# A change to a kernel

A Trainium2 kernel in raw Bass. Each change is traced through the code before it is run; then its result is given, and at the end why.

## The inputs

The reference program's inputs, by name, type and shape:

~~~text
x: float32 [4, 256, 256]
ctx_512: float32 [4, 256, 64]
L0_xattn_Wq: float32 [64, 64]
L0_xattn_Wk: float32 [64, 64]
L0_xattn_gamma_raw: float32 []
L0_ffn_router_w: float32 [8, 256]
L0_ffn_gate_w: float32 [8, 688, 256]
L0_ffn_up_w: float32 [8, 688, 256]
L0_ffn_down_w: float32 [8, 256, 688]
~~~

## The kernel

This version passes the check below. Parts that the changes do not touch are left out, as marked.

~~~python
import concourse.bass as bass
from concourse import mybir
from contextlib import ExitStack
F32 = mybir.dt.float32
F32R = mybir.dt.float32r
F16 = mybir.dt.float16
I32 = mybir.dt.int32
U32 = mybir.dt.uint32
ALU = mybir.AluOpType
ACT = mybir.ActivationFunctionType
AX = mybir.AxisListType
P = 128
B, N, D = 4, 256, 64
H = 256
TOK = B * N
NT = TOK // P
# ... lines 17 to 19 left out
E, F = 8, 688
KC = H // P
FCH = F // 2
FB = (F + P - 1) // P
FREST = F - (FB - 1) * P
GU_COLS = 2 * KC * F
W_COLS = GU_COLS + FB * H
MAXT = TOK // P
EPS = 1e-5
LOWEST = -3.4e38
SKIP = 4096.0
ROW = H + E
# ... lines 32 to 44 stand in the diff
        self.xg = [sb(f"xg{name}{i}", [P, ROW], F32) for i in range(gather_slots)]
        self.xt_hi = sb(f"xt_hi{name}", [P, KC, P], F32R)
        self.xt_lo = sb(f"xt_lo{name}", [P, KC, P], F32R)
        self.h = sb(f"h{name}", [P, FB * P], F32)
        self.y = sb(f"y{name}", [P, H], F32)
        self.from_rows = [sb(f"from_rows{name}{i}", [P, 1], U32) for i in range(gather_slots)]
        self.to_rows = sb(f"to_rows{name}", [P, 1], U32)
        self.gathered = [sem(f"gathered{name}{i}") for i in range(gather_slots)]
        self.from_listed = sem(f"from_listed{name}")
        self.to_listed = sem(f"to_listed{name}")
        self.x_transposed = sem(f"x_transposed{name}")
        self.x_hi_ready = sem(f"x_hi_ready{name}")
        self.x_ready = sem(f"x_ready{name}")
        self.gu_done = [sem(f"gu_done{name}{c}") for c in range(2)]
        self.silu_ready = [sem(f"silu_ready{name}{c}") for c in range(2)]
        self.h_ready = [sem(f"h_ready{name}{c}") for c in range(2)]
        self.h_transposed = [sem(f"h_transposed{name}{c}") for c in range(2)]
        self.ht_hi_ready = [sem(f"ht_hi_ready{name}{c}") for c in range(2)]
# ... lines 63 to 72 stand in the diff
    out_view = out.rearrange("b (r p) d -> p (b r) d", p=P)
    out_rows = out.rearrange("b n d -> (b n) d")
    scratch_view = scratch.rearrange("(j p) d -> p j d", p=P)
    ctx = ExitStack()
    with ctx:
        def sb(name, shape, dt):
            return ctx.enter_context(nc.sbuf_tensor(name, shape, dt))
        def sem(name):
            return ctx.enter_context(nc.semaphore(name))
        ps = ctx.enter_context(nc.psum_tensor("ps", [P, 8, 512], F32))
        xs = sb("xs", [P, NT, H], F32)
        x2 = sb("x2", [P, NT, H], F32)
        xn = sb("xn", [P, NT, ROW], F32)
        ctx_sb = sb("ctx_sb", [D, TOK], F32)
        wq_sb = sb("wq_sb", [D, D], F32)
        wk_sb = sb("wk_sb", [D, D], F32)
        qT = sb("qT", [D, TOK], F32)
        kT = sb("kT", [D, TOK], F32)
# ... lines 91 to 121 left out
        iota_hi = sb("iota_hi", [P, E * MAXT], F32)
        id1 = sb("id1", [P, NT], F32)
        lim = sb("lim", [P, MAXT], F32)
# ... lines 125 to 128 left out
        idxf = sb("idxf", [P, B, 2, TPB], F32)
        onehot = sb("onehot", [P, B, 2, TPB, E], F32)
        picked = sb("picked", [P, NT, E], F16)
        before = sb("before", [P, NT + 1, E], F16)
# ... lines 133 to 135 left out
        rank_i = sb("rank_i", [P, 2, TPB], I32)
        lo_i = sb("lo_i", [P, 2, TPB], I32)
        hi_i = sb("hi_i", [P, 2, TPB], I32)
        lo_f = sb("lo_f", [P, 2, TPB], F32)
        hi_f = sb("hi_f", [P, 2, TPB], F32)
        oh_lo = sb("oh_lo", [P, 2, TPB, P], F16)
        oh_hi = sb("oh_hi", [P, 2, TPB, E * MAXT], F16)
        id_hi = sb("id_hi", [P, 2, TPB, E * MAXT], F16)
        idm = sb("idm", [P, E * MAXT], F32)
        pad = sb("pad", [P, E * MAXT], F32)
        gather_ids = sb("gather_ids", [P, E * MAXT], U32)
        scatter_ids = sb("scatter_ids", [P, MAXT + E * MAXT], U32)
        counts = sb("counts", [P, E], F32)
        over = sb("over", [P, E, MAXT - 2], F32)
# ... lines 150 to 157 stand in the diff
        silu = [sb(f"silu{c}", [P, FCH], F32) for c in range(2)]
        ht_hi = sb("ht_hi", [P, FB, P], F32R)
        ht_lo = sb("ht_lo", [P, FB, P], F32R)
        A = TileClass("A", sb, sem, 2)
        Bc = TileClass("B", sb, sem, 2)
        C = TileClass("C", sb, sem, 1)
        x_loaded, ctx_loaded, small_loaded = sem("x_loaded"), sem("ctx_loaded"), sem("small_loaded")
        raw_loaded = [sem(f"raw_loaded{i}") for i in range(2)]
        w_hi_ready = [sem(f"w_hi_ready{i}") for i in range(2)]
        w_lo_gu = [sem(f"w_lo_gu{i}") for i in range(2)]
        w_lo_d = [sem(f"w_lo_d{i}") for i in range(2)]
        const_step, const_ready = sem("const_step"), sem("const_ready")
        cleared = sem("cleared")
        waits_passed = sem("waits_passed")
        proj_done, qk_ready = sem("proj_done"), sem("qk_ready")
        sim_done, sim_copied, sig_ready = sem("sim_done"), sem("sim_copied"), sem("sig_ready")
        gamma_ready, gamma_parts = sem("gamma_ready"), sem("gamma_parts")
        stats1_ready, ln1_ready, base_ready = sem("stats1_ready"), sem("ln1_ready"), sem("base_ready")
        pool_step, dve_step = sem("pool_step"), sem("dve_step")
        att_ready, sum_done, x2_ready = sem("att_ready"), sem("sum_done"), sem("x2_ready")
        stats2_ready, ln2_ready, xn_ready = sem("stats2_ready"), sem("ln2_ready"), sem("xn_ready")
        xnt_done, xnt_ready, logits_done = sem("xnt_done"), sem("xnt_ready"), sem("logits_done")
        diff_ready, prob_ready, row_ready = sem("diff_ready"), sem("prob_ready"), sem("row_ready")
# ... lines 181 to 186 stand in the diff
        def own_instruction(eng):
            eng.sem_inc(waits_passed, 1)
# ... lines 189 to 196 stand in the diff
                sp.dma_start(raw[slot][:, 0:KC * F], gate[e]).then_inc(raw_loaded[slot], 16)
                sp.dma_start(raw[slot][:, KC * F:GU_COLS], up[e]).then_inc(raw_loaded[slot], 16)
                sp.dma_start(raw[slot][:, GU_COLS:W_COLS - H], down[e]).then_inc(raw_loaded[slot], 16)
                sp.dma_start(raw[slot][0:FREST, W_COLS - H:W_COLS], down_rest[e]).then_inc(raw_loaded[slot], 16)
            sp.dma_start(ctx_sb[:], ctxT).then_inc(ctx_loaded, 16)
            sp.dma_start(wq_sb[:], wqT).then_inc(ctx_loaded, 16)
            sp.dma_start(wk_sb[:], wkT).then_inc(ctx_loaded, 16)
            sp.dma_start(xs[:], x_view).then_inc(x_loaded, 16)
            sp.dma_start(gam[:], gamma.partition_broadcast(P)).then_inc(small_loaded, 16)
            sp.dma_start(rw[:], routerT).then_inc(small_loaded, 16)
# ... lines 207 to 216 stand in the diff
                for s in range(2):
                    sp.wait_ge(w_lo_gu[s], 4 * q + 4)
                    sp.wait_ge(w_lo_d[s], 2 * q + 2)
                    e = 2 * q + s + 2
                    for dst, src in ((raw[s][:, 0:KC * F], gate), (raw[s][:, KC * F:GU_COLS], up),
                                     (raw[s][:, GU_COLS:W_COLS - H], down),
                                     (raw[s][0:FREST, W_COLS - H:W_COLS], down_rest)):
                        sp.dma_start(dst, src[bass.ds(e, 1)].rearrange("a p c -> p (a c)"))\
                          .then_inc(raw_loaded[s], 16)
        @block.tensor
        def _(pe):
# ... lines 228 to 233 left out
            for b in range(B):
# ... lines 235 to 240 left out
            for b in range(B):
                pe.wait_ge(att_ready, TPB * (b + 1))
                if b:
                    pe.wait_ge(x2_ready, b)
                for r in range(TPB):
                    o = ps[:, SUM, r * N:(r + 1) * N]
                    nc.tensor.matmul(o, ident[:], att[:, b * TPB + r, :], start=True, stop=False)
                    for c in range(TPB):
                        last = nc.tensor.matmul(ps[:, SUM, r * N + c * P:r * N + (c + 1) * P],
                                                att[:, b * TPB + c, r * P:(r + 1) * P], ident[:],
                                                start=False, stop=(c == TPB - 1))
                last.then_inc(sum_done, 1)
# ... lines 253 to 255 left out
                for r in range(TPB):
                    for k in range(KC):
                        last = nc.tensor.transpose(ps[:, XNT, (r * KC + k) * P:(r * KC + k + 1) * P],
                                                   xn[:, b * TPB + r, k * P:(k + 1) * P], ident[:])
                last.then_inc(xnt_done, 1)
# ... lines 261 to 263 left out
                for r in range(TPB):
                    for k in range(KC):
                        last = nc.tensor.matmul(ps[:, LOG, r * E:(r + 1) * E], xnT[:, r, k, :], rw[:, k, :],
                                                start=(k == 0), stop=(k == KC - 1))
                last.then_inc(logits_done, 1)
                pe.wait_ge(picked_ready, b + 1)
                j = slice(b * TPB, (b + 1) * TPB)
                o = ps[:, LOG, 64:64 + TPB * E]
                nc.tensor.matmul(o, earlier[:], picked[:, j, :].rearrange("p j e -> p (j e)"), start=True, stop=False)
                nc.tensor.matmul(o, ones_h[:], before[:, j, :].rearrange("p j e -> p (j e)"),
                                 start=False, stop=True).then_inc(rank_done, 1)
                if b == B - 1:
                    nc.tensor.matmul(ps[:, LOG, 128:128 + E], ones_h[:], before[:, NT, :],
                                     start=True, stop=True).then_inc(counts_done, 1)
                pe.wait_ge(ids_in_ready, b + 1)
                for c in range(2):
                    for r in range(TPB):
                        last = nc.tensor.matmul(ps[:, IDS, 0:E * MAXT], oh_lo[:, c, r, :], id_hi[:, c, r, :],
# ... lines 282 to 288 stand in the diff
                    last = nc.tensor.transpose(ps[:, XB, k * P:(k + 1) * P], t.xg[slot][:, k * P:(k + 1) * P], ident[:])
# ... lines 290 to 296 stand in the diff
                        hi_w, lo_w = w_hi[s][:, lo:lo + FCH], w_lo[s][:, lo:lo + FCH]
                        o = ps[:, bank, 0:FCH]
                        nc.tensor.matmul(o, t.xt_hi[:, k, :], hi_w, start=(k == 0), stop=False)
                        nc.tensor.matmul(o, t.xt_hi[:, k, :], lo_w, start=False, stop=False)
                        last = nc.tensor.matmul(o, t.xt_lo[:, k, :], hi_w, start=False, stop=(k == KC - 1))
# ... lines 302 to 308 stand in the diff
                    last.then_inc(t.h_transposed[i], 1)
            def down_product(t, n, s):
# ... lines 311 to 319 stand in the diff
                    nc.tensor.matmul(o, ht_hi[:, f, :], lo_w, start=False, stop=False)
                    last = nc.tensor.matmul(o, ht_lo[:, f, :], hi_w, start=False, stop=(f == FB - 1))
# ... lines 322 to 395 stand in the diff
            x_transpose(A, 0, 0, 1)
            with pe.Fori(0, E // 2 - 1) as q:
                expert(q, 0, False)
                expert(q, 1, False)
# ... lines 400 to 408 stand in the diff
            act.wait_ge(proj_done, 4)
            for half in range(2):
                nc.scalar.activation(qT[:, half * 512:(half + 1) * 512], ps[0:D, 4 + half, :], ACT.Copy,
                                     scale=1.0 / 16.0).then_inc(qk_ready, 1)
                nc.scalar.activation(kT[:, half * 512:(half + 1) * 512], ps[0:D, 6 + half, :], ACT.Copy)\
                  .then_inc(qk_ready, 1)
            for b in range(B):
                j = slice(b * TPB, (b + 1) * TPB)
                act.wait_ge(sim_done, TPB * (b + 1))
                nc.scalar.activation(sim[:, j, :], ps[:, SIM[b], :].rearrange("p (r n) -> p r n", r=TPB),
                                     ACT.Copy).then_inc(sim_copied, 1)
            act.wait_ge(small_loaded, 32)
            nc.scalar.activation(g_full[:], gam[:], ACT.Sigmoid).then_inc(gamma_ready, 1)
            for b in range(B):
# ... lines 423 to 432 left out
            for b in range(B):
                act.wait_ge(ln2_ready, b + 1)
                for r in range(TPB):
                    j = b * TPB + r
                    nc.scalar.activation(xn[:, j, 0:H], x2[:, j, :], ACT.Identity, scale=rstd2[:, j:j + 1],
                                         bias=nmr2[:, j:j + 1]).then_inc(xn_ready, 1)
                act.wait_ge(xnt_done, b + 1)
                if b:
                    act.wait_ge(logits_done, b)
                nc.scalar.activation(xnT[:], ps[:, XNT, :].rearrange("p (r k t) -> p r k t", r=TPB, k=KC), ACT.Copy)\
                  .then_inc(xnt_ready, 1)
                act.wait_ge(diff_ready, b + 1)
                js = slice(b * TPB, (b + 1) * TPB)
# ... lines 446 to 484 stand in the diff
                if s == 0:
                    with act.If(q > 0):
                        ht_high(Bc, e - 1)
                else:
                    ht_high(Bc, e - 1)
# ... lines 490 to 513 stand in the diff
                expert(q, 1, False)
            expert(E // 2 - 1, 0, False)
            expert(E // 2 - 1, 1, True)
            ht_high(Bc, E - 1)
        @block.vector
        def _(dve):
            steps = [0]
            def step(ins):
                steps[0] += 1
                ins.then_inc(dve_step, 1)
# ... lines 524 to 526 left out
            for t in (A, Bc, C):
# ... lines 528 to 561 left out
            def residual(b):
# ... lines 563 to 566 left out
                nc.vector.scalar_tensor_tensor(x2[:, j, :], ps[:, SUM, :].rearrange("p (r n) -> p r n", r=TPB),
                                               g_half[:, 0:1], xs[:, j, :], ALU.mult, ALU.add).then_inc(x2_ready, 1)
                dve.wait_ge(x2_ready, b + 1)
                for r in range(TPB):
                    nc.vector.bn_stats(stats[:, b * TPB + r, :], x2[:, b * TPB + r, :]).then_inc(dve_step, 1)
# ... lines 572 to 575 left out
            def pick(b):
# ... lines 577 to 593 left out
                step(nc.vector.tensor_tensor(picked[:, j, :], onehot[:, b, 0], onehot[:, b, 1], ALU.add))
                for r in range(TPB):
                    t = b * TPB + r
                    ins = nc.vector.tensor_tensor(before[:, t + 1, :], before[:, t, :], picked[:, t, :], ALU.add)
# ... lines 598 to 605 left out
                nc.vector.tensor_tensor(xn[:, j, H:ROW], wsel[:, 0], wsel[:, 1], ALU.add).then_inc(row_ready, 1)
            def place(b):
# ... lines 608 to 614 left out
                step(nc.vector.tensor_reduce(rank[:], rsel[:], AX.X, ALU.add))
# ... lines 616 to 621 left out
                nc.vector.scalar_tensor_tensor(hi_f[:], idxf[:, b], float(MAXT), hi_i[:], ALU.mult, ALU.add)\
# ... lines 623 to 625 left out
                bl, bh = [P, 2, TPB, P], [P, 2, TPB, E * MAXT]
# ... lines 627 to 633 left out
            for b in range(B):
# ... lines 635 to 642 left out
            residual(B - 1)
            pick(B - 1)
            dve.wait_ge(counts_done, 1)
            step(nc.vector.tensor_copy(counts[:], ps[:, LOG, 128:128 + E]))
            bc = [P, E, MAXT - 2]
            step(nc.vector.tensor_tensor(over[:], counts[:, :, None].to_broadcast(bc),
                                         lim[:, None, 2:MAXT].to_broadcast(bc), ALU.is_gt))
            step(nc.vector.tensor_reduce(extra[:], over[:], AX.X, ALU.add))
            step(nc.vector.memset(extra_before[:, 0:1], 0.0))
            for e in range(1, E):
                step(nc.vector.tensor_tensor(extra_before[:, e:e + 1], extra_before[:, e - 1:e], extra[:, e - 1:e],
                                             ALU.add))
            step(nc.vector.tensor_scalar(extra_serial[:], extra[:], -1.0, 0.0, ALU.add, ALU.max))
# ... lines 656 to 662 stand in the diff
            nc.vector.tensor_scalar(pad[:], ps[:, IDS, 0:E * MAXT], 0.0, SKIP, ALU.is_equal, ALU.mult)\
              .then_inc(dve_step, 1)
            steps[0] += 2
# ... lines 666 to 698 stand in the diff
                    for i in pieces:
                        dve.wait_ge(w_hi_ready[1 - s], len(PIECES) * (q + s) + i + 1)
# ... lines 701 to 714 stand in the diff
                    with dve.If(q > 0):
# ... lines 716 to 754 stand in the diff
                expert(q, 1, False)
# ... lines 756 to 762 stand in the diff
            def step(ins):
                steps[0] += 1
                ins.then_inc(pool_step, 1)
                pool.wait_ge(pool_step, steps[0])
            nc.gpsimd.memset(ones_f[:], 1.0).then_inc(const_step, 1)
            nc.gpsimd.memset(ones_h[:], 1.0).then_inc(const_step, 1)
            nc.gpsimd.memset(minus_half[:], -0.5).then_inc(const_step, 1)
            pool.wait_ge(const_step, 3)
            nc.gpsimd.affine_select(out=ident[:], in_=ones_f[:], compare_op=ALU.is_equal, fill=0.0, base=0,
                                    pattern=[[-1, P]], channel_multiplier=1).then_inc(const_step, 1)
# ... lines 773 to 777 left out
            nc.gpsimd.iota(iota_hi[:], pattern=[[1, E * MAXT]], base=0, channel_multiplier=0, **imprecise)\
              .then_inc(const_step, 1)
            nc.gpsimd.iota(id1[:], pattern=[[P, NT]], base=1, channel_multiplier=1, **imprecise).then_inc(const_step, 1)
            nc.gpsimd.iota(lim[:], pattern=[[P, MAXT]], base=0, channel_multiplier=0, **imprecise).then_inc(const_step, 1)
            pool.wait_ge(const_step, 10)
            pool.sem_inc(const_ready, 1)
            pool.wait_ge(gamma_ready, 1)
            nc.gpsimd.tensor_scalar(g_half[:], g_full[:], 0.5, 0.0, ALU.mult, ALU.add).then_inc(gamma_parts, 1)
            nc.gpsimd.tensor_scalar(g_rest[:], g_full[:], -1.0, 1.0, ALU.mult, ALU.add).then_inc(gamma_parts, 1)
            nc.gpsimd.tensor_scalar(g_neg[:], g_full[:], 1.0, -1.0, ALU.mult, ALU.add).then_inc(gamma_parts, 1)
            pool.wait_ge(stats1_ready, NT)
            pool.wait_ge(gamma_parts, 3)
            step(nc.gpsimd.tensor_scalar(ve[:], mv1[:, :, 1], 1.0, EPS, ALU.mult, ALU.add))
            step(nc.gpsimd.tensor_tensor(rstd[:], ve[:], minus_half[:], ALU.pow))
            nc.gpsimd.tensor_scalar(ln_scale[:], rstd[:], g_rest[:, 0:1], 1.0, ALU.mult, ALU.add).then_inc(ln1_ready, 1)
            step(nc.gpsimd.tensor_tensor(lnb[:], rstd[:], mv1[:, :, 0], ALU.mult))
            nc.gpsimd.tensor_scalar(ln_bias[:], lnb[:], g_neg[:, 0:1], 0.0, ALU.mult, ALU.add).then_inc(ln1_ready, 1)
            def split_lo(slot, uses, i):
                pool.wait_ge(w_hi_ready[slot], len(PIECES) * uses + i + 1)
                nc.gpsimd.tensor_tensor(piece(w_lo[slot], i), piece(raw[slot], i), piece(w_hi[slot], i).bitcast(F32),
                                        ALU.subtract).then_inc((w_lo_gu if i < len(GU_PIECES) else w_lo_d)[slot], 1)
            for b in range(B):
                j = slice(b * TPB, (b + 1) * TPB)
                pool.wait_ge(stats2_ready, TPB * (b + 1))
                step(nc.gpsimd.tensor_scalar(ve2[:, j], mv2[:, j, 1], 1.0, EPS, ALU.mult, ALU.add))
# ... lines 803 to 808 stand in the diff
            def gather(t, n, e, tile, slot):
# ... lines 810 to 894 stand in the diff
    from concourse import mybir as my
    from concourse.bass_utils import run_bass_kernel_spmd as run
    a = {k: np.asarray(v) for k, v in inputs.items()}
    e, f, h = a["L0_ffn_gate_w"].shape
    kc = h // 128
    whole = f // 128 * 128
    down_t = a["L0_ffn_down_w"].transpose(0, 2, 1)
    def contraction_first(w):
        return w.reshape(e, f, kc, 128).transpose(0, 3, 2, 1).reshape(e, 128, kc * f)
    laid_out = {
# ... lines 905 to 924 left out
~~~

## The check

Each version is built for the chip and then run in the instruction-level simulator with its race detector on. The run must end, and the outputs must be finite and agree with the reference within bounds. A version can fail by a data race, a semaphore race, a deadlock, NaN or inf, wrong values, a read of memory that it has not written, or a refusal by the build. The simulator fills memory that was never written with NaN and refuses most reads of bytes that still belong to an earlier tile.

## Change 1, to the kernel above

~~~diff
--- before.py
+++ after.py
@@ -32,13 +32,13 @@
 GU_PIECES = [(i * F, F) for i in range(2 * KC)]
 D_PIECES = [(GU_COLS + i * (FB * H // 2), FB * H // 2) for i in range(2)]
 PIECES = GU_PIECES + D_PIECES
-POOL_PIECES = (3, 5)
-DVE_PIECES = (0, 1, 2, 4)
 SIM = [0, 1, 2, 3]
 SUM, XNT, LOG, IDS = 4, 5, 6, 7
 GB, UB = [0, 2], [1, 3]
 TB = [4, 6]
 XB, YB = 5, 7
+def after(tiles):
+    return tiles + 1
 class TileClass:
     def __init__(self, name, sb, sem, gather_slots):
         self.name = name
@@ -63,10 +63,11 @@
         self.ht_ready = [sem(f"ht_ready{name}{c}") for c in range(2)]
         self.down_done = sem(f"down_done{name}")
         self.y_ready = sem(f"y_ready{name}")
-        self.scattered = [sem(f"scattered{name}{i}") for i in range(gather_slots)]
-    def wait_scattered_before(self, eng, q, s, back=0):
-        slot, tiles = {-1: (s, q + 1), 0: (1 - s, q + s), 1: (s, q)}[back]
-        eng.wait_ge(self.scattered[slot], 16 * tiles)
+    def start_counts(self, eng):
+        for s in (self.from_listed, self.to_listed, self.x_transposed, self.x_hi_ready, self.x_ready, *self.gu_done,
+                  *self.silu_ready, *self.h_ready, *self.h_transposed, *self.ht_hi_ready, *self.ht_ready,
+                  self.down_done, self.y_ready):
+            eng.sem_inc(s, 1)
 def xattn_moe_kernel(nc, x, ctxT, wqT, wkT, gamma, routerT, gate, up, down, down_rest, out):
     scratch = nc.dram_tensor("xn_rows", (TOK, ROW), F32, kind="Internal").ap()
     x_view = x.rearrange("b (r p) d -> p (b r) d", p=P)
@@ -150,8 +151,8 @@
         extra = sb("extra", [P, E], F32)
         extra_serial = sb("extra_serial", [P, E], F32)
         extra_before = sb("extra_before", [P, E], F32)
-        ctl = sb("ctl", [P, 4, E], I32)
-        EXTRA, SO_FAR, SERIAL, PIPED = range(4)
+        ctl = sb("ctl", [P, 3, E], I32)
+        EXTRA, SO_FAR, SERIAL = range(3)
         raw = [sb(f"raw{i}", [P, W_COLS], F32) for i in range(2)]
         w_hi = [sb(f"w_hi{i}", [P, W_COLS], F32R) for i in range(2)]
         w_lo = [sb(f"w_lo{i}", [P, W_COLS], F32R) for i in range(2)]
@@ -181,6 +182,7 @@
         picked_ready, rank_done, ids_in_ready = sem("picked_ready"), sem("rank_done"), sem("ids_in_ready")
         ids_done, counts_done, lists_ready = sem("ids_done"), sem("counts_done"), sem("lists_ready")
         x2_stored, rows_stored = sem("x2_stored"), sem("rows_stored")
+        landed = sem("landed")
         block = ctx.enter_context(nc.Block())
         def piece(w, i):
             return w[:, PIECES[i][0]:PIECES[i][0] + PIECES[i][1]]
@@ -189,8 +191,7 @@
         def load_control(eng, e):
             at = slice(e, e + 1) if isinstance(e, int) else bass.ds(e, 1)
             return [eng.value_load(ctl[0:1, row, at], min_val=0, max_val=top)
-                    for row, top in ((EXTRA, MAXT - 2), (SO_FAR, 2 * TOK // P), (SERIAL, MAXT - 3),
-                                     (PIPED, 2 * TOK // P))]
+                    for row, top in ((EXTRA, MAXT - 2), (SO_FAR, 2 * TOK // P), (SERIAL, MAXT - 3))]
         @block.sync
         def _(sp):
             def load_expert(e, slot):
@@ -207,10 +208,13 @@
             sp.wait_ge(cleared, 2)
             load_expert(0, 0)
             load_expert(1, 1)
+            for t in (A, Bc, C):
+                t.start_counts(sp)
             for b in range(B):
                 j = slice(b * TPB, (b + 1) * TPB)
-                sp.wait_ge(x2_ready, b + 1)
-                sp.dma_start(out_view[:, j, :], x2[:, j, :]).then_inc(x2_stored, 16)
+                if b < B - 1:
+                    sp.wait_ge(x2_ready, b + 1)
+                    sp.dma_start(out_view[:, j, :], x2[:, j, :]).then_inc(x2_stored, 16)
                 sp.wait_ge(row_ready, b + 1)
                 sp.dma_start(scratch_view[:, j, :], xn[:, j, :]).then_inc(rows_stored, 16)
             with sp.Fori(0, E // 2 - 1) as q:
@@ -282,7 +286,7 @@
                                                 start=(b == 0 and c == 0 and r == 0),
                                                 stop=(b == B - 1 and c == 1 and r == TPB - 1))
                 last.then_inc(ids_done, 1)
-            pe.wait_ge(lists_ready, 6)
+            pe.wait_ge(lists_ready, 5)
             def x_transpose(t, n, slot, gathers):
                 pe.wait_ge(t.gathered[slot], 16 * gathers)
                 for k in range(KC):
@@ -290,7 +294,7 @@
                 last.then_inc(t.x_transposed, 1)
             def gate_up(t, n, c, s):
                 if c == 0:
-                    pe.wait_ge(t.x_ready, n + 1)
+                    pe.wait_ge(t.x_ready, after(n + 1))
                 for bank, m in ((GB[c], 0), (UB[c], 1)):
                     for k in range(KC):
                         lo = (m * KC + k) * F + c * FCH
@@ -302,7 +306,7 @@
                 last.then_inc(t.gu_done[c], 1)
             def h_transpose(t, n):
                 for i, blocks in enumerate((range(0, 4), range(4, FB))):
-                    pe.wait_ge(t.h_ready[1 - i], n + 1)
+                    pe.wait_ge(t.h_ready[1 - i], after(n + 1))
                     for f in blocks:
                         last = nc.tensor.transpose(ps[:, TB[i], (f % 4) * P:(f % 4 + 1) * P],
                                                    t.h[:, f * P:(f + 1) * P], ident[:])
@@ -311,9 +315,9 @@
                 o = ps[:, YB, 0:H]
                 for f in range(FB):
                     if f == 0:
-                        pe.wait_ge(t.ht_ready[0], n + 1)
+                        pe.wait_ge(t.ht_ready[0], after(n + 1))
                     if f == 4:
-                        pe.wait_ge(t.ht_ready[1], n + 1)
+                        pe.wait_ge(t.ht_ready[1], after(n + 1))
                     lo = GU_COLS + f * H
                     hi_w, lo_w = w_hi[s][:, lo:lo + H], w_lo[s][:, lo:lo + H]
                     nc.tensor.matmul(o, ht_hi[:, f, :], hi_w, start=(f == 0), stop=False)
@@ -322,74 +326,73 @@
                 last.then_inc(t.down_done, 1)
             def expert(q, s, last):
                 e = 2 * q + s
-                extras, so_far, serial, piped = load_control(pe, e)
+                extras, so_far, serial = load_control(pe, e)
                 pe.wait_ge(w_lo_gu[s], 4 * q + 4)
                 def previous_b_transpose():
                     h_transpose(Bc, e - 1)
-                def previous_b_down(c_count):
-                    pe.wait_ge(A.y_ready, e)
-                    pe.wait_ge(C.y_ready, c_count)
+                def previous_b_down():
+                    pe.wait_ge(A.y_ready, after(e))
+                    pe.wait_ge(C.y_ready, after(so_far))
                     down_product(Bc, e - 1, 1 - s)
-                with pe.If(serial > 0):
-                    pe.wait_ge(A.x_ready, e + 1)
-                    pe.wait_ge(Bc.h_ready[0], e)
-                    pe.wait_ge(Bc.h_ready[1], e)
-                    pe.wait_ge(A.y_ready, e)
-                    pe.wait_ge(w_lo_d[s], 2 * q + 2)
-                    own_instruction(pe)
-                    with pe.Fori(0, serial) as t:
-                        n = so_far + t
-                        pe.wait_ge(C.y_ready, n)
-                        x_transpose(C, n, 0, n + 1)
-                        gate_up(C, n, 0, s)
-                        gate_up(C, n, 1, s)
-                        h_transpose(C, n)
-                        down_product(C, n, s)
-                pe.wait_ge(A.x_ready, e + 1)
+                pe.wait_ge(A.x_ready, after(e + 1))
                 x_transpose(Bc, e, s, q + 1)
-                pe.wait_ge(Bc.h_ready[0], e)
+                pe.wait_ge(Bc.h_ready[0], after(e))
                 gate_up(A, e, 0, s)
                 if s == 0:
                     with pe.If(q > 0):
                         previous_b_transpose()
                 else:
                     previous_b_transpose()
-                pe.wait_ge(Bc.h_ready[1], e)
+                pe.wait_ge(Bc.h_ready[1], after(e))
                 gate_up(A, e, 1, s)
-                def b_down(c_count):
+                def b_down():
                     if s == 0:
                         with pe.If(q > 0):
-                            previous_b_down(c_count)
+                            previous_b_down()
                     else:
-                        previous_b_down(c_count)
+                        previous_b_down()
                 def next_a():
                     if not last:
-                        pe.wait_ge(Bc.x_ready, e + 1)
+                        pe.wait_ge(Bc.x_ready, after(e + 1))
                         x_transpose(A, e + 1, 1 - s, q + 1 + s)
                 with pe.If(extras > 0):
-                    n = piped
-                    pe.wait_ge(Bc.x_ready, e + 1)
+                    n = so_far
+                    pe.wait_ge(Bc.x_ready, after(e + 1))
                     x_transpose(C, n, 0, n + 1)
-                    b_down(n)
+                    b_down()
                     h_transpose(A, e)
                     gate_up(C, n, 0, s)
-                    pe.wait_ge(Bc.y_ready, e)
+                    pe.wait_ge(Bc.y_ready, after(e))
                     pe.wait_ge(w_lo_d[s], 2 * q + 2)
                     down_product(A, e, s)
                     gate_up(C, n, 1, s)
                     next_a()
-                    pe.wait_ge(C.h_ready[0], n + 1)
+                    pe.wait_ge(C.h_ready[0], after(n + 1))
                     gate_up(Bc, e, 0, s)
                     h_transpose(C, n)
                     gate_up(Bc, e, 1, s)
-                    pe.wait_ge(A.y_ready, e + 1)
+                    pe.wait_ge(A.y_ready, after(e + 1))
                     down_product(C, n, s)
+                    if not last:
+                        pe.wait_ge(A.x_ready, after(e + 2))
+                    with pe.If(serial > 0):
+                        pe.wait_ge(Bc.h_ready[0], after(e + 1))
+                        pe.wait_ge(Bc.h_ready[1], after(e + 1))
+                        own_instruction(pe)
+                        with pe.Fori(0, serial) as t:
+                            n = so_far + 1 + t
+                            pe.wait_ge(C.y_ready, after(n))
+                            x_transpose(C, n, 0, n + 1)
+                            gate_up(C, n, 0, s)
+                            gate_up(C, n, 1, s)
+                            h_transpose(C, n)
+                            down_product(C, n, s)
                 with pe.Else():
-                    b_down(so_far)
+                    b_down()
                     h_transpose(A, e)
                     next_a()
                     gate_up(Bc, e, 0, s)
-                    pe.wait_ge(Bc.y_ready, e)
+                    pe.wait_ge(Bc.y_ready, after(e))
                     pe.wait_ge(w_lo_d[s], 2 * q + 2)
                     down_product(A, e, s)
                     gate_up(Bc, e, 1, s)
@@ -400,9 +403,9 @@
             expert(E // 2 - 1, 0, False)
             expert(E // 2 - 1, 1, True)
             h_transpose(Bc, E - 1)
-            extras, so_far, _, _ = load_control(pe, E - 1)
-            pe.wait_ge(A.y_ready, E)
-            pe.wait_ge(C.y_ready, so_far + extras)
+            extras, so_far, _ = load_control(pe, E - 1)
+            pe.wait_ge(A.y_ready, after(E))
+            pe.wait_ge(C.y_ready, after(so_far + extras))
             down_product(Bc, E - 1, 1)
         @block.scalar
         def _(act):
@@ -446,39 +449,34 @@
                 nc.scalar.activation(prob[:, 0, js], diff[:, js], ACT.Sigmoid).then_inc(prob_ready, 1)
                 nc.scalar.activation(prob[:, 1, js], diff[:, js], ACT.Sigmoid, scale=-1.0).then_inc(prob_ready, 1)
             def x_hi(t, n):
-                act.wait_ge(t.x_transposed, n + 1)
+                act.wait_ge(t.x_transposed, after(n + 1))
                 nc.scalar.activation(t.xt_hi[:], ps[:, XB, 0:H].rearrange("p (k t) -> p k t", k=KC), ACT.Copy)\
                   .then_inc(t.x_hi_ready, 1)
             def gate_silu(t, n, c):
-                act.wait_ge(t.gu_done[c], n + 1)
+                act.wait_ge(t.gu_done[c], after(n + 1))
                 nc.scalar.activation(silu[c][:], ps[:, GB[c], 0:FCH], ACT.Silu).then_inc(t.silu_ready[c], 1)
             def ht_high(t, n):
                 for i, (f0, f1) in enumerate(((0, 4), (4, FB))):
-                    act.wait_ge(t.h_transposed[i], n + 1)
+                    act.wait_ge(t.h_transposed[i], after(n + 1))
                     nc.scalar.activation(ht_hi[:, f0:f1, :],
                                          ps[:, TB[i], 0:(f1 - f0) * P].rearrange("p (f t) -> p f t", t=P),
                                          ACT.Copy).then_inc(t.ht_hi_ready[i], 1)
             def expert(q, s, last):
                 e = 2 * q + s
-                extras, so_far, serial, piped = load_control(act, e)
+                extras, so_far, serial = load_control(act, e)
                 def split_next(*pieces):
                     if last:
                         return
                     for i in pieces:
                         if i == 0:
                             act.wait_ge(raw_loaded[1 - s], 64 * (q + s + 1))
-                            act.wait_ge(Bc.gu_done[1], e)
+                            act.wait_ge(Bc.gu_done[1], after(e))
+                            act.wait_ge(C.gu_done[1], after(so_far))
                         if i == len(GU_PIECES):
-                            act.wait_ge(Bc.down_done, e)
+                            act.wait_ge(Bc.down_done, after(e))
+                            act.wait_ge(C.down_done, after(so_far))
                         nc.scalar.activation(piece(w_hi[1 - s], i), piece(raw[1 - s], i), ACT.Copy)\
                           .then_inc(w_hi_ready[1 - s], 1)
-                with act.If(serial > 0):
-                    with act.Fori(0, serial) as t:
-                        n = so_far + t
-                        x_hi(C, n)
-                        gate_silu(C, n, 0)
-                        gate_silu(C, n, 1)
-                        ht_high(C, n)
                 x_hi(Bc, e)
                 split_next(0)
                 gate_silu(A, e, 0)
@@ -490,24 +488,33 @@
                 split_next(1)
                 gate_silu(A, e, 1)
                 with act.If(extras > 0):
-                    n = piped
+                    n = so_far
                     x_hi(C, n)
                     ht_high(A, e)
                     gate_silu(C, n, 0)
                     gate_silu(C, n, 1)
                     if not last:
                         x_hi(A, e + 1)
+                    split_next(2)
                     gate_silu(Bc, e, 0)
                     ht_high(C, n)
                 with act.Else():
                     ht_high(A, e)
                     if not last:
                         x_hi(A, e + 1)
+                    split_next(2)
                     gate_silu(Bc, e, 0)
-                split_next(2, 3)
+                split_next(3, 4)
                 gate_silu(Bc, e, 1)
-                split_next(4, 5)
-            act.wait_ge(lists_ready, 6)
+                split_next(5)
+                with act.If(serial > 0):
+                    with act.Fori(0, serial) as t:
+                        n = so_far + 1 + t
+                        x_hi(C, n)
+                        gate_silu(C, n, 0)
+                        gate_silu(C, n, 1)
+                        ht_high(C, n)
+            act.wait_ge(lists_ready, 5)
             x_hi(A, 0)
             with act.Fori(0, E // 2 - 1) as q:
                 expert(q, 0, False)
@@ -656,7 +663,6 @@
             nc.vector.tensor_copy(ctl[:, EXTRA, :], extra[:]).then_inc(lists_ready, 1)
             nc.vector.tensor_copy(ctl[:, SO_FAR, :], extra_before[:]).then_inc(lists_ready, 1)
             nc.vector.tensor_copy(ctl[:, SERIAL, :], extra_serial[:]).then_inc(lists_ready, 1)
-            nc.vector.tensor_tensor(ctl[:, PIPED, :], extra_before[:], extra_serial[:], ALU.add).then_inc(lists_ready, 1)
             place(B - 1)
             dve.wait_ge(ids_done, B)
             nc.vector.tensor_scalar(idm[:], ps[:, IDS, 0:E * MAXT], -1.0, 0.0, ALU.add, ALU.max).then_inc(dve_step, 1)
@@ -666,33 +672,30 @@
             dve.wait_ge(dve_step, steps[0])
             nc.vector.tensor_copy(gather_ids[:], idm[:]).then_inc(lists_ready, 1)
             nc.vector.tensor_tensor(scatter_ids[:, MAXT:], idm[:], pad[:], ALU.add).then_inc(lists_ready, 1)
-            dve.wait_ge(lists_ready, 6)
+            dve.wait_ge(lists_ready, 5)
             def x_lo(t, n):
-                dve.wait_ge(t.x_hi_ready, n + 1)
+                dve.wait_ge(t.x_hi_ready, after(n + 1))
                 nc.vector.tensor_tensor(t.xt_lo[:], ps[:, XB, 0:H].rearrange("p (k t) -> p k t", k=KC),
                                         t.xt_hi[:].bitcast(F32), ALU.subtract).then_inc(t.x_ready, 1)
             def hidden(t, n, c):
-                dve.wait_ge(t.silu_ready[c], n + 1)
-                dve.wait_ge(t.h_transposed[1], n)
+                dve.wait_ge(t.silu_ready[c], after(n + 1))
+                dve.wait_ge(t.h_transposed[1], after(n))
                 nc.vector.tensor_tensor(t.h[:, c * FCH:(c + 1) * FCH], silu[c][:], ps[:, UB[c], 0:FCH],
                                         ALU.mult).then_inc(t.h_ready[c], 1)
             def ht_low(t, n):
                 for i, (f0, f1) in enumerate(((0, 4), (4, FB))):
-                    dve.wait_ge(t.ht_hi_ready[i], n + 1)
+                    dve.wait_ge(t.ht_hi_ready[i], after(n + 1))
                     nc.vector.tensor_tensor(ht_lo[:, f0:f1, :],
                                             ps[:, TB[i], 0:(f1 - f0) * P].rearrange("p (f t) -> p f t", t=P),
                                             ht_hi[:, f0:f1, :].bitcast(F32), ALU.subtract).then_inc(t.ht_ready[i], 1)
-            def weigh(t, n, slot, e, q, s, back=0):
-                dve.wait_ge(t.down_done, n + 1)
-                if t is C:
-                    dve.wait_ge(C.scattered[0], 16 * n)
-                else:
-                    t.wait_scattered_before(dve, q, s, back)
+            def weigh(t, n, slot, e):
+                dve.wait_ge(t.down_done, after(n + 1))
+                dve.wait_ge(t.to_listed, after(n + 1))
                 nc.vector.tensor_scalar(t.y[:], ps[:, YB, 0:H], t.xg[slot][:, bass.ds(H + e, 1)], None,
                                         ALU.mult).then_inc(t.y_ready, 1)
             def expert(q, s, last):
                 e = 2 * q + s
-                extras, so_far, serial, piped = load_control(dve, e)
+                extras, so_far, serial = load_control(dve, e)
                 def split_next(*pieces):
                     if last:
                         return
@@ -701,14 +704,6 @@
                         nc.vector.tensor_tensor(piece(w_lo[1 - s], i), piece(raw[1 - s], i),
                                                 piece(w_hi[1 - s], i).bitcast(F32), ALU.subtract)\
                           .then_inc((w_lo_gu if i < len(GU_PIECES) else w_lo_d)[1 - s], 1)
-                with dve.If(serial > 0):
-                    with dve.Fori(0, serial) as t:
-                        n = so_far + t
-                        x_lo(C, n)
-                        hidden(C, n, 0)
-                        hidden(C, n, 1)
-                        ht_low(C, n)
-                        weigh(C, n, 0, e, q, s)
                 x_lo(Bc, e)
                 hidden(A, e, 0)
                 if s == 0:
@@ -716,39 +711,47 @@
                         ht_low(Bc, e - 1)
                 else:
                     ht_low(Bc, e - 1)
-                split_next(0)
+                split_next(1)
                 hidden(A, e, 1)
                 def weigh_b():
                     if s == 0:
                         with dve.If(q > 0):
-                            weigh(Bc, e - 1, 1 - s, e - 1, q, s, back=1)
+                            weigh(Bc, e - 1, 1 - s, e - 1)
                     else:
-                        weigh(Bc, e - 1, 1 - s, e - 1, q, s, back=1)
+                        weigh(Bc, e - 1, 1 - s, e - 1)
                 with dve.If(extras > 0):
-                    n = piped
+                    n = so_far
                     x_lo(C, n)
                     weigh_b()
                     ht_low(A, e)
                     hidden(C, n, 0)
-                    weigh(A, e, s, e, q, s)
+                    weigh(A, e, s, e)
                     hidden(C, n, 1)
                     if not last:
                         x_lo(A, e + 1)
                     hidden(Bc, e, 0)
                     ht_low(C, n)
-                    split_next(1)
+                    split_next(2)
                     hidden(Bc, e, 1)
-                    weigh(C, n, 0, e, q, s)
+                    weigh(C, n, 0, e)
                 with dve.Else():
                     weigh_b()
                     ht_low(A, e)
                     if not last:
                         x_lo(A, e + 1)
-                    split_next(1)
+                    split_next(2)
                     hidden(Bc, e, 0)
-                    weigh(A, e, s, e, q, s)
+                    weigh(A, e, s, e)
                     hidden(Bc, e, 1)
-                split_next(2, 4)
+                split_next(3, 5)
+                with dve.If(serial > 0):
+                    with dve.Fori(0, serial) as t:
+                        n = so_far + 1 + t
+                        x_lo(C, n)
+                        hidden(C, n, 0)
+                        hidden(C, n, 1)
+                        ht_low(C, n)
+                        weigh(C, n, 0, e)
             x_lo(A, 0)
             with dve.Fori(0, E // 2 - 1) as q:
                 expert(q, 0, False)
@@ -756,7 +759,7 @@
             expert(E // 2 - 1, 0, False)
             expert(E // 2 - 1, 1, True)
             ht_low(Bc, E - 1)
-            weigh(Bc, E - 1, 1, E - 1, E // 2 - 1, 1)
+            weigh(Bc, E - 1, 1, E - 1)
         @block.gpsimd
         def _(pool):
             steps = [0]
@@ -803,6 +806,8 @@
                 step(nc.gpsimd.tensor_tensor(rstd2[:, j], ve2[:, j], minus_half[:, j], ALU.pow))
                 step(nc.gpsimd.tensor_tensor(nm2[:, j], rstd2[:, j], mv2[:, j, 0], ALU.mult))
                 nc.gpsimd.tensor_scalar(nmr2[:, j], nm2[:, j], -1.0, 0.0, ALU.mult, ALU.add).then_inc(ln2_ready, 1)
+                if b == B - 1:
+                    pool.dma_start(out_view[:, j, :], x2[:, j, :]).then_inc(landed, 16)
                 if b < B - 1:
                     split_lo(0, 0, 2 * b)
                     split_lo(0, 0, 2 * b + 1)
@@ -810,85 +815,67 @@
                 own_instruction(pool)
                 nc.gpsimd.tensor_copy(t.from_rows[slot][:], gather_ids[:, bass.ds(e * MAXT + tile, 1)])\
                   .then_inc(t.from_listed, 1)
-                pool.wait_ge(t.from_listed, n + 1)
+                pool.wait_ge(t.from_listed, after(n + 1))
                 own_instruction(pool)
                 pool.indirect_dma_start(out=t.xg[slot][:], out_offset=None, in_=scratch,
                                         in_offset=bass.IndirectOffsetOnAxis(ap=t.from_rows[slot][:], axis=0))\
                     .then_inc(t.gathered[slot], 16)
-            def scatter(t, n, e, tile, slot):
+            def scatter(t, n, e, tile, scatters_before):
+                pool.wait_ge(landed, 16 * (scatters_before + 1))
                 own_instruction(pool)
                 nc.gpsimd.tensor_copy(t.to_rows[:], scatter_ids[:, bass.ds((e + 1) * MAXT + tile, 1)])\
                   .then_inc(t.to_listed, 1)
-                pool.wait_ge(t.to_listed, n + 1)
-                pool.wait_ge(t.y_ready, n + 1)
+                pool.wait_ge(t.to_listed, after(n + 1))
+                pool.wait_ge(t.y_ready, after(n + 1))
                 own_instruction(pool)
                 pool.indirect_dma_start(out=out_rows, in_=t.y[:], in_offset=None,
                                         out_offset=bass.IndirectOffsetOnAxis(ap=t.to_rows[:], axis=0),
                                         bounds_check=TOK - 1, oob_is_err=False, compute_op=ALU.add)\
-                    .then_inc(t.scattered[slot], 16)
-            pool.wait_ge(lists_ready, 6)
+                    .then_inc(landed, 16)
+            pool.wait_ge(lists_ready, 5)
             pool.wait_ge(rows_stored, 16 * B)
             gather(A, 0, 0, 0, 0)
             gather(Bc, 0, 0, 1, 0)
-            pool.wait_ge(x2_stored, 16 * B)
+            pool.wait_ge(x2_stored, 16 * (B - 1))
+            pool.wait_ge(landed, 16)
             def expert(q, s, last):
                 e = 2 * q + s
-                extras, so_far, serial, piped = load_control(pool, e)
-                with pool.If(serial > 0):
-                    A.wait_scattered_before(pool, q, s)
-                    own_instruction(pool)
-                    with pool.Fori(0, serial) as t:
-                        n = so_far + t
-                        pool.wait_ge(C.scattered[0], 16 * n)
-                        gather(C, n, e, 3 + t, 0)
-                        scatter(C, n, e, 3 + t, 0)
+                extras, so_far, serial = load_control(pool, e)
                 with pool.If(extras > 0):
-                    pool.wait_ge(C.y_ready, piped)
-                    gather(C, piped, e, 2, 0)
+                    pool.wait_ge(C.y_ready, after(so_far))
+                    gather(C, so_far, e, 2, 0)
                 if not last:
                     gather(A, e + 1, e + 1, 0, 1 - s)
-                    split_lo(1 - s, q + s, 3)
                 def previous_b():
-                    A.wait_scattered_before(pool, q, s)
-                    Bc.wait_scattered_before(pool, q, s, back=1)
-                    pool.wait_ge(C.scattered[0], 16 * before_b)
-                    scatter(Bc, e - 1, e - 1, 1, 1 - s)
-                with pool.If(extras > 0):
-                    before_b = piped
-                    if s == 0:
-                        with pool.If(q > 0):
-                            previous_b()
-                    else:
+                    scatter(Bc, e - 1, e - 1, 1, 2 * e - 1 + so_far)
+                if s == 0:
+                    with pool.If(q > 0):
                         previous_b()
-                with pool.Else():
-                    before_b = so_far
-                    if s == 0:
-                        with pool.If(q > 0):
-                            previous_b()
-                    else:
-                        previous_b()
+                else:
+                    previous_b()
                 if not last:
                     gather(Bc, e + 1, e + 1, 1, 1 - s)
-                Bc.wait_scattered_before(pool, q, s)
-                A.wait_scattered_before(pool, q, s)
-                scatter(A, e, e, 0, s)
+                    split_lo(1 - s, q + s, 0)
+                scatter(A, e, e, 0, 2 * e + so_far)
                 with pool.If(extras > 0):
-                    A.wait_scattered_before(pool, q, s, back=-1)
-                    pool.wait_ge(C.scattered[0], 16 * piped)
-                    scatter(C, piped, e, 2, 0)
+                    scatter(C, so_far, e, 2, 2 * e + 1 + so_far)
                 if not last:
-                    split_lo(1 - s, q + s, 5)
+                    split_lo(1 - s, q + s, 4)
+                with pool.If(serial > 0):
+                    with pool.Fori(0, serial) as t:
+                        n = so_far + 1 + t
+                        pool.wait_ge(C.y_ready, after(n))
+                        gather(C, n, e, 3 + t, 0)
+                        scatter(C, n, e, 3 + t, 2 * e + 1 + n)
             with pool.Fori(0, E // 2 - 1) as q:
                 expert(q, 0, False)
                 expert(q, 1, False)
             expert(E // 2 - 1, 0, False)
             expert(E // 2 - 1, 1, True)
-            extras, so_far, _, _ = load_control(pool, E - 1)
-            A.wait_scattered_before(pool, E // 2 - 1, 1, back=-1)
-            Bc.wait_scattered_before(pool, E // 2 - 1, 1)
-            pool.wait_ge(C.scattered[0], 16 * (so_far + extras))
-            scatter(Bc, E - 1, E - 1, 1, 1)
-            Bc.wait_scattered_before(pool, E // 2 - 1, 1, back=-1)
+            extras, so_far, _ = load_control(pool, E - 1)
+            scatter(Bc, E - 1, E - 1, 1, 2 * E - 1 + so_far + extras)
+            pool.wait_ge(landed, 16 * (2 * E + so_far + extras + 1))
+            own_instruction(pool)
 def kernel(**inputs):
     import numpy as np
     import concourse.bacc as bacc
~~~

### Trace

1. The hunks in order.
 - Constants: two unused piece tuples go; `after(tiles)` returns `tiles + 1`.
 - `TileClass`: `scattered` semaphores go; `start_counts` increments 19 semaphores per class by 1.
 - `ctl`: 4 rows to 3. PIPED is dropped and `lists_ready` targets go from 6 to 5. Semaphore `landed` is new.
 - SP: `start_counts` follows the first weight loads; the x2 store of b=3 leaves SP.
 - PE: the serial C loop moves from the head of `expert` to the end of the extras branch; C's first tile becomes `so_far`. All per-tile waits but those on `gathered` use `after`.
 - ACT: serial loop at the end; pieces split in places 0, 1, 2, (3,4), 5; new waits on `C.gu_done[1]` and `C.down_done`.
 - DVE: serial loop at the end; pieces 1, 2, 3, 5; `weigh` waits on `to_listed`.
 - Pool: x2 store of b=3 on `landed`; pieces 0 and 4; every scatter waits for and increments `landed`; serial loop at the end.

2. Start counts. Is SP's +1 ordered against the engines' increments? SP runs `t.start_counts(sp)` before `sp.dma_start(scratch_view...)`, which raises `rows_stored`. Pool passes `pool.wait_ge(rows_stored, 16 * B)` before the first `gather`, and PE's first `x_transpose` needs `gathered`. All per-tile increments of A, Bc and C descend from that. So `A.x_transposed >= 2` takes SP's 1 and PE's first. `Bc.h_ready[0] >= after(0) = 1` is met by SP alone, since `hidden(Bc,0,0)` needs a later PE `gate_up`. The 19 listed semaphores cover each one used with `after`; `gathered` is excluded and keeps `16 * gathers`. No ambiguous count.

3. `lists_ready`: the writers are EXTRA, SO_FAR, SERIAL, `gather_ids` and `scatter_ids`, five. `ctl` rows 0 to 2 are read, and all three are written. The semaphore total falls by four (5 `scattered` out, 1 `landed` in).

4. The x2 store of b=3 on Pool. Pool has passed `stats2_ready >= TPB*4`; DVE passes `x2_ready` before `bn_stats`, so x2 is written. `landed` reaches 16; `x2_stored` is awaited at `16 * (B - 1)` = 48 for three stores. Both are awaited before the first scatter.

5. `landed` arithmetic, for extras x_e.
 - e=0: scatter A waits 16*(0+0+1)=16. With extras, C 0 waits 16*2; serial n=1 waits 16*(1+1+1)=48, after store, A0 and C0: 3*16. Correct.
 - e=1, `so_far`=x_0: B0 waits 16*(2-1+x_0+1), namely store, A0 and x_0 C tiles. A1 waits 16*(2+x_0+1). Correct.
 - Middle e=4: B3 waits on 4 A, 3 B and `so_far` C, 7+so_far = `2 * e - 1 + so_far`.
 - End: B7 waits 15+so_far+extras+1; the final wait is 16*(16+so_far+extras+1).
 Only one increment source is in flight at a time, so the rule that a shared DMA semaphore may fill early, which the Trainium skill's DMA page states, is not met here. Accumulating scatters to `out` are serialised by full counts.

6. Does `weigh` overwrite `t.y` under the previous scatter's read? The old `scattered` waits are gone. `weigh` now waits `t.to_listed >= after(n+1)`, and that increment comes from the copy behind `pool.wait_ge(landed, 16 * (scatters_before + 1))`. All earlier scatters, the same class's included, have landed. The same wait protects `to_rows`.

7. Gathers. A(e+1) writes slot 1-s, last used by A(e-1), whose `y_ready` Pool awaited in its scatter. B(e+1) follows scatter B(e-1), same slot. C waits `C.y_ready >= after(n)`, so tile n-1's `xg` and `from_rows` are finished. The highest tile is 3+4=7, below MAXT=8.

8. New deadlock risk: `weigh` needs Pool to arrive. DVE's order is weigh B(e-1), A(e), C; Pool's scatter order is B(e-1), A(e), C. Between them Pool has `split_lo(..., 0)`, needing ACT's piece 0, issued after `x_hi(Bc, e)`; its raw data needs only expert e-1's completed splits. Pool's piece 4 comes after scatter C; ACT reaches it after `ht_high(C, n)` and `Bc.down_done >= after(e)`, raised by `b_down` early in PE's expert e. `b_down` needs `A.y_ready` of e-1 and `C.y_ready` of all `so_far`, finished by DVE in the previous expert. No cycle there. DVE piece 1 needs ACT's piece 1, placed before `gate_silu(A, e, 1)`; DVE's own is before `hidden(A, e, 1)`. Piece 2 is before ACT's `gate_silu(Bc, e, 0)` in both branches, after `x_hi(A, e+1)`, whose gather Pool issued before scatter B(e-1).

9. Serial loop across engines, n = so_far+1. Pool awaits `C.y_ready`, gathers, scatters. PE awaits the same, transposes into XB. Is XB free? A(e+1) was the last user: `pe.wait_ge(A.x_ready, after(e + 2))`; when `last`, C's own `gate_up` awaited `C.x_ready`. Banks 0/1 and 2/3 were last used by B(e): `Bc.h_ready[0]` and `[1]` at `after(e + 1)`. TB banks: `down_product(C)` awaited `ht_ready`. YB: `C.y_ready`. `ht_hi`/`ht_lo`: rewritten only after a later `h_transpose`, behind the previous down product; matmuls complete in program order by the TensorE page of the Trainium skill.
 ACT and DVE run their loops after B(e), in PE's order. The trip count is `serial` on all four engines, and serial>0 implies extras>1, so PE's nesting agrees with their unnested loops.

10. After the loop, expert e+1. `gate_up(A, e+1, 0)` reuses banks that C last used; `h_transpose(C, n)` awaited both `C.h_ready`. `x_transpose(Bc)` reuses XB after C's `x_ready`. `b_down` awaits `C.y_ready >= after(so_far)`.

11. Could the next weights overwrite slots that serial C tiles still read? In expert e+1 ACT rewrites the slot of e. Piece 0 awaits `Bc.gu_done[1]` and `C.gu_done[1] >= after(so_far)`, with so_far counting all tiles of e; piece 4 awaits the two `down_done`. `w_lo` writes hang on `w_hi_ready`, raised in order 0 to 5 by one engine, so they inherit those waits. `C.down_done` may already be one higher; PE's increments are in order, so the one needed stays fixed.

12. Piece counts. Gate/up: Pool 0, DVE 1,2,3 = 4; down: Pool 4, DVE 5 = 2. SP and PE await 4q+4 and 2q+2. `w_hi_ready` uses: e=0 gives slot 1 base 0; e=1 gives slot 0 base 6, after the preamble's six. Raw reload for q=0 awaits 4 and 2. Fine.

13. Builder form. A wait directly before `pe.If(serial > 0)` stands where the old code had `w_lo_gu` before the same If; a nested If last inside a branch followed by Else was in Pool's old code. The Fori in PE is preceded by `own_instruction(pe)`. Operands stay on legal engines; Pool touches only SBUF and DRAM.

14. Weighing. No fault was found. The riskiest new access is `weigh` writing `t.y` with the scattered waits removed, closed by `dve.wait_ge(t.to_listed, after(n + 1))` behind Pool's `landed` wait; next is the serial C tile's weight read, closed by `act.wait_ge(C.gu_done[1], after(so_far))` and its `down_done` twin. What is left is how the detector regards SP's start increments. The forecast is a pass.

Verdict before the run: it passes the check (chance of passing: 82 in 100).

### Result

The version passed the check.

## Why change 1 passed

A near version deadlocked:

~~~text
DeadlockException: Deadlock detected!
simulate(): machine quiescent with 7 timeline(s) still parked — deadlock:
  Core 0: ACT waits for PE, PE waits for DVE, DVE waits for PL, PL waits for ACT.
  The program has branches, so an instruction said to be still to come may never run.
  Core 0: ACT is stuck at I-2285 (Activation, kernel.py:459): gu_doneC1 (Sem149) is 1 and must be >= 2. PE I-521 (Matmult, kernel.py:307) adds 1 on each pass of its loop, and PE is stuck in that loop at I-894; 7 more instructions would add to it.
[cut]
~~~

From that version to this one (the hunks that bear on the fault; 5 others are left out):

~~~diff
--- before.py
+++ after.py
@@ -504,8 +503,9 @@
                     if not last:
                         x_hi(A, e + 1)
+                    split_next(2)
                     gate_silu(Bc, e, 0)
-                split_next(2, 3)
+                split_next(3, 4)
                 gate_silu(Bc, e, 1)
-                split_next(4, 5)
+                split_next(5)
                 with act.If(serial > 0):
                     with act.Fori(0, serial) as t:
@@ -847,5 +847,4 @@
                 if not last:
                     gather(A, e + 1, e + 1, 0, 1 - s)
-                    split_lo(1 - s, q + s, 3)
                 def previous_b():
                     scatter(Bc, e - 1, e - 1, 1, 2 * e - 1 + so_far)
@@ -857,9 +856,10 @@
                 if not last:
                     gather(Bc, e + 1, e + 1, 1, 1 - s)
+                    split_lo(1 - s, q + s, 0)
                 scatter(A, e, e, 0, 2 * e + so_far)
                 with pool.If(extras > 0):
                     scatter(C, so_far, e, 2, 2 * e + 1 + so_far)
                 if not last:
-                    split_lo(1 - s, q + s, 5)
+                    split_lo(1 - s, q + s, 4)
                 with pool.If(serial > 0):
                     with pool.Fori(0, serial) as t:
~~~

The risky place is `weigh`, which now waits for `t.to_listed`. Pool raises that only inside `scatter`, so no Pool wait ahead of `previous_b()` may depend on `weigh_b()`.

In the near version `split_lo(1 - s, q + s, 3)` stood ahead of it. ACT issued piece 3 in `split_next(2, 3)`, after the extras branch's `gate_silu(C, n, 1)`. PE runs `gate_up(C, n, 1, s)` only after `pe.wait_ge(Bc.y_ready, after(e))`, which needs DVE's `weigh_b()`. The message gives this ring of ACT, PE, DVE and Pool. It names `gu_doneC1` at 1, wanting 2: the start count alone, with tile C 0 missing. The semaphores of the other three are likely `Bc.y_ready`, `Bc.to_listed` and `w_hi_ready`.

Here Pool reaches `previous_b()` with no wait on this expert's splits. Piece 0 follows it, and ACT issues that piece right after `x_hi(Bc, e)`, ahead of every wait on this expert's C tiles; its own wait, `act.wait_ge(C.gu_done[1], after(so_far))`, covers only earlier experts' tiles. Piece 4 comes after the scatters of A and C.

The kernel before the change also had piece 3 ahead of `previous_b()`. Besides `down_done`, its `weigh` waited only for earlier scatters, through `wait_scattered_before` or `C.scattered[0]`, so DVE did not need Pool to reach the current one.

The rule comes from the code and the message: queues that wait on each other must admit one common order.

On a chip. No chip run of this version is shown, and a pass in the simulator leaves that open.

The trace in hindsight. The forecast was right. Step 8 decided it: it set DVE's order of `weigh` against Pool's order of `scatter`, then asked of each Pool split whether ACT could reach it. Its note that piece 0 is "issued after `x_hi(Bc, e)`" is what breaks the ring, though it did not name piece 3 as the one that would close it. Recounted: 19 start counts per class, `lists_ready` at 5, `landed` at 16, 32 and 48 for expert 0 with extras, and a highest tile of 7. The result settles for the simulator the doubt over SP's start increments and the builder forms of step 13. Step 12's six preamble pieces rest partly on left-out ACT and DVE lines.

To carry over. When a consumer's wait moves to a semaphore that another queue raises late in its own order, list every wait ahead of that increment on that queue, in each branch, and check that none depends on the consumer.
